# A change to a kernel

A Trainium2 kernel in raw Bass. Each change is traced through the code before it is run; then its result is given, and at the end why.

## The inputs

The reference program's inputs, by name, type and shape:

~~~text
x: float32 [8, 256, 256]
ctx_1024: float32 [8, 256, 256]
fside_Bx1xSxS2_0: float32 [8, 1, 256, 256]
L0_attn_in_proj_w: float32 [256, 1288]
L0_attn_conv_weight: float32 [768, 1, 4]
L0_attn_conv_bias: float32 [768]
L0_attn_dt_bias: float32 [8]
L0_attn_A_log: float32 [8]
L0_attn_D_param: float32 [8]
L0_attn_norm_weight: float32 [512]
L0_attn_out_proj_w: float32 [512, 256]
L0_xattn_Wq: float32 [1024, 256]
L0_xattn_Wk: float32 [1024, 256]
L0_xattn_Wv: float32 [1024, 256]
L0_xattn_Wo: float32 [256, 1024]
L0_ffn_g1: float32 [256]
L0_ffn_g2: float32 [256]
L0_ffn_wq: float32 [256, 256]
L0_ffn_wk: float32 [256, 64]
L0_ffn_wv: float32 [256, 64]
L0_ffn_wo: float32 [256, 256]
L0_ffn_gate: float32 [256, 4]
L0_ffn_w1: float32 [4, 256, 768]
L0_ffn_w2: float32 [4, 768, 256]
L0_ffn_w3: float32 [4, 256, 768]
~~~

## The kernel

This version passes the check below. Parts that the changes do not touch are left out, as marked.

~~~python
from contextlib import ExitStack
import numpy as np
import concourse.bass as bass
from concourse import mybir
F32 = mybir.dt.float32
I32 = mybir.dt.int32
FR = mybir.dt.float32r
ALU = mybir.AluOpType
ACT = mybir.ActivationFunctionType
AX_X = mybir.AxisListType.X
P = 128
B, S, D = 8, 256, 256
KD = D // P
TOK = B * S
GT = 4
NG = TOK // (P * GT)
GN = GT * P
QT = S // P
DI, NST, NH, HD, TAPS = 512, 128, 8, 64, 4
# ... lines 20 to 24 left out
XI = XH * XD
ET = XI // P
VW = XD + 1
AH, AKV, AD = 16, 4, 16
REP = AH // AKV
AQKV = (AH + 2 * AKV) * AD
AVW = AD + 1
RMS_EPS = 1.1920928955078125e-07
NE, HID = 4, 3 * D
HT = HID // P
NEG = -1e30
C_ID, C_UPTO, C_AFTER, C_CAUSAL, C_ROW, C_LOW = 0, 128, 256, 384, 640, 644
# ... lines 37 to 53 left out
def semaphores(nc, ctx, stage, names):
    return {n: ctx.enter_context(nc.semaphore(f"{stage}_{n}")) for n in names.split()}
# ... lines 56 to 58 left out
def split_matmul(pe, out, a, b, start, stop):
    (ah, al), (bh, bl) = a, b
    pe.matmul(out, ah, bl, start=start, stop=False)
    pe.matmul(out, al, bh, start=False, stop=False)
    return pe.matmul(out, ah, bh, start=False, stop=stop)
# ... lines 64 to 78 left out
def inverse_root(dve, ch, out, var, eps, tmp):
    ch.link(dve.tensor_scalar(tmp[1], var, eps, None, ALU.add))
    inverse_root_of(dve, ch, out, tmp)
# ... lines 82 to 89 left out
        ch.link(dve.scalar_tensor_tensor(out=out, in0=t, scalar=1.5, in1=out, op0=ALU.add, op1=ALU.mult))
# ... lines 91 to 98 left out
def transposes_in(pe, src, ident, banks, tiles, ready, done):
    for t in range(GT):
        pe.wait_ge(ready, t + 1)
        for k in range(tiles):
            ins = pe.transpose(banks[k][:, t * P:(t + 1) * P], src[:, t, k * P:(k + 1) * P], ident)
            if t == GT - 1:
                ins.then_inc(done, 1)
def part_high(act, out, psum, scale=None):
    if scale is None:
        return act.activation(out, psum, ACT.Copy)
    return act.activation(out, psum, ACT.Identity, scale=scale)
def part_low(dve, out, psum, high, scale=None):
    return dve.scalar_tensor_tensor(out=out, in0=psum, scalar=1.0 if scale is None else scale,
                                    in1=high.bitcast(F32), op0=ALU.mult, op1=ALU.subtract)
def load_weights(nc, ctx, I, W, K, XN, ps, stored):
# ... lines 114 to 118 left out
    with ExitStack() as own:
        st, mv, rstd, nt = (own.enter_context(nc.sbuf_tensor(f"w_{n}", shape, F32)) for n, shape in
                            (("st", [P, GT, 6]), ("mv", [P, GT, 2]), ("rstd", [P, GT]), ("nt", [P, 2, GT])))
        xn = own.enter_context(nc.sbuf_tensor("w_xn", [P, GT, D], F32))
# ... lines 123 to 159 left out
                    pool.tensor_tensor(W[n][1][:], raw[n][:], W[n][0][:].bitcast(F32), ALU.subtract).then_inc(s["low"], 1)
# ... lines 161 to 180 left out
                dve.tensor_tensor(W[n][1][:], raw[n][:], W[n][0][:].bitcast(F32), ALU.subtract).then_inc(s["low"], 1)
# ... lines 182 to 187 left out
def stage_mamba(nc, ctx, g, I, W, K, XN, XG, CX, ps, s, last):
    with ExitStack() as own:
        def sb(name, shape, dt=F32):
            return own.enter_context(nc.sbuf_tensor("a_" + name, shape, dt))
        y = sb("y", [P, GT, DI])
        st, nt = sb("st", [P, GT, 6]), sb("nt", [P, 2, GT])
        uh, ul = K["uh"], K["ul"]
# ... lines 195 to 207 left out
        ss, rs = sb("ss", [P, GT]), sb("rs", [P, GT])
        yh, yl = sb("yh", [P, GT, XT, P], FR), sb("yl", [P, GT, XT, P], FR)
        T, J, DB, YO, SM = ps[0:2], ps[2:4], ps[4:6], ps[6], ps[7]
        ZB = (YO, DB[1], T[1], DB[0])
        ident = K["const"][:, C_ID:C_ID + P]
        upto, after = K["const"][:, C_UPTO:C_UPTO + P], K["const"][:, C_AFTER:C_AFTER + P]
# ... lines 214 to 233 left out
        def _(pe):
# ... lines 235 to 289 left out
                pe.sem_inc(s["D"], 1)
# ... lines 291 to 311 left out
            def project(t):
                pe.wait_ge(s["yl"], t + 1)
                if t >= 2:
                    pe.wait_ge(s["res"], t - 1)
                for k in range(XT):
                    ins = split_matmul(pe, DB[t % 2][:, 0:D], (yh[:, t, k, :], yl[:, t, k, :]),
                                       [w[:, k, :] for w in W["wout"]], k == 0, k == XT - 1)
                ins.then_inc(s["O"], 1)
# ... lines 320 to 331 left out
        def _(act):
            act.wait_ge(s["dtp"], 1)
            act.activation(dtf, SM[0:NH, :], ACT.Copy).then_inc(s["dtf"], 1)
            for n in range(CT + 1):
                if n < CT:
# ... lines 337 to 340 left out
                    act.activation(cv[:, n % 2, :], J[n % 2][:], ACT.Identity, bias=K["tapb"][:, f:f + 1],
                                   scale=K["taps"][:, f, TAPS - 1:TAPS]).then_inc(s["cv"], 1)
# ... lines 343 to 355 left out
            def squares(t):
                act.wait_ge(s["yg"], t + 1)
                if t:
                    act.wait_ge(s["ss"], t)
                act.activation(sq, y[:, t, :], ACT.Square, accum_out=ss[:, t:t + 1]).then_inc(s["ss"], 1)
# ... lines 361 to 375 left out
        def _(dve):
            ch = Chain(dve, s["chain"])
            def convolve(n):
# ... lines 379 to 381 left out
                src = J[n % 2][:].rearrange("p (b l) -> p b l", b=2)
# ... lines 383 to 391 left out
            def activate(n):
                dve.wait_ge(s["th"], n + 1)
                dve.wait_ge(s["conv"], n + 1)
                dve.scalar_tensor_tensor(out=xs[:, ORDER[n], :], in0=th[:, n % 2, :], scalar=1.0, in1=cv[:, n % 2, :],
                                         op0=ALU.add, op1=ALU.mult).then_inc(s["xs"], 1)
# ... lines 397 to 401 left out
            dve.scalar_tensor_tensor(out=e[:], in0=r[:], scalar=-2.0, in1=v[:], op0=ALU.mult,
                                     op1=ALU.add).then_inc(s["nv"], 1)
# ... lines 404 to 425 left out
            def gates():
                for t in range(GT):
                    dve.wait_ge(s["zt"], t + 1)
                    dve.scalar_tensor_tensor(out=zg[:, t, :], in0=zg[:, t, :], scalar=1.0, in1=ZB[t][:],
                                             op0=ALU.add, op1=ALU.mult).then_inc(s["zg"], 1)
            def front(t):
# ... lines 432 to 441 left out
                dve.tensor_tensor(heads(xd[:, t % 2, :]), heads(T[t % 2][:]), wide(dt[:, t, :]), ALU.mult).then_inc(s["dx"], 1)
                dve.tensor_tensor(heads(y[:, t, :]), heads(T[t % 2][:]), wide(K["dpar"][:]), ALU.mult).then_inc(s["xd"], 1)
# ... lines 444 to 454 left out
            def mid(t):
                dve.wait_ge(s["Y"], t + 1)
                dve.wait_ge(s["xd"], t + 1)
                dve.tensor_tensor(y[:, t, :], y[:, t, :], J[t % 2][:], ALU.add).then_inc(s["y"], 1)
# ... lines 459 to 466 left out
            def low(t):
                dve.wait_ge(s["yh"], t + 1)
                part_low(dve, yl[:, t].rearrange("p k n -> p (k n)"), T[t % 2][:],
                         yh[:, t].rearrange("p k n -> p (k n)")).then_inc(s["yl"], 1)
            for i in range(GT + 1):
                if i < GT:
                    if i == 0:
                        gates()
                        dve.wait_ge(last["stored"], 48)
                    dve.wait_ge(s["xT"], i + 1)
# ... lines 477 to 483 left out
            dve.wait_ge(s["ss"], GT)
            inverse_root(dve, ch, rs[:], ss[:], 4 * DI * SSM_EPS, (nt[:, 0], nt[:, 1]))
            for t in range(GT):
                dve.wait_ge(s["O"], t + 1)
                dve.scalar_tensor_tensor(out=XG[:, t, :], in0=DB[t % 2][:, 0:D], scalar=rs[:, t:t + 1],
                                         in1=XN[:, t, :], op0=ALU.mult, op1=ALU.add).then_inc(s["res"], 1)
# ... lines 490 to 492 left out
def stage_cross(nc, ctx, g, W, K, XG, CX, ps, s, last):
    with ExitStack() as own:
        def sb(name, shape, dt=F32):
            return own.enter_context(nc.sbuf_tensor("b_" + name, shape, dt))
        st, rstd, nt = sb("st", [P, GT, 6]), sb("rstd", [P, GT]), sb("nt", [P, 2, GT])
        mv = K["moments"]
        xn = sb("xn", [P, GT, D])
        uh, ul = K["uh"], K["ul"]
# ... lines 501 to 510 left out
        ot = sb("ot", [P, GT, XI])
        PJ, S3, T2, O2 = ps[0], ps[1:4], ps[4:6], ps[6:8]
        ident = K["const"][:, C_ID:C_ID + P]
        NU = ET * 2
        NHD = 2 * NU
# ... lines 516 to 523 left out
        def _(pool):
            pool.memset(va[:, :, :, XD], 1.0).then_inc(s["ones"], 1)
        @block.tensor
        def _(pe):
            pe.wait_ge(s["cl"], 1)
            for n in range(NV):
                t, half = n // 2, n % 2
                bank = (PJ, *S3)[n % 4]
# ... lines 532 to 538 left out
            pe.wait_ge(s["ul"], KD)
            def project(j, which):
                n = 2 * j + which
                if n:
                    pe.wait_ge(s["qk"], n)
                else:
                    pe.wait_ge(s["va"], NV // 2)
                    pe.wait_ge(s["v"], NV // 2)
                w, x = (W["wq"], (uh, ul)) if which == 0 else (W["wk"], c)
                for k in range(KD):
                    ins = split_matmul(pe, PJ[:], [a[:, k, j * P:(j + 1) * P] for a in w],
                                       [a[:, k, :] for a in x], k == 0, k == KD - 1)
                ins.then_inc(s["QK"], 1)
            def scores(n):
# ... lines 553 to 556 left out
                if n >= 3:
                    pe.wait_ge(s["sm"], 2 * (n - 2))
# ... lines 559 to 562 left out
                ins.then_inc(s["S"], 1)
            def turn(n):
                pe.wait_ge(s["ex"], 2 * (n + 1))
# ... lines 566 to 571 left out
                ins.then_inc(s["T"], 1)
            def values(n):
# ... lines 574 to 583 left out
                ins.then_inc(s["PV"], 1)
            project(0, 0)
            project(0, 1)
            pe.wait_ge(s["ones"], 1)
# ... lines 588 to 602 left out
            def turn_heads(t, i):
                if t:
                    pe.wait_ge(s["ol"], 2 * t - 1 + i)
# ... lines 606 to 608 left out
                ins.then_inc(s["oT"], 1)
            def project_out(t, i):
                pe.wait_ge(s["ol"], 2 * t + i + 1)
# ... lines 612 to 616 left out
                ins.then_inc(s["R"], 1)
# ... lines 618 to 625 left out
        def _(act):
            act.activation(eh[:].rearrange("p (k n) -> p k n", k=KD), cr[:], ACT.Copy).then_inc(s["ch"], 1)
            for n in range(0, NV, 2):
                t, half, bank = n // 2, n % 2, (PJ, *S3)[n % 4]
                act.wait_ge(s["V"], n + 1)
                act.activation(va[:, t, half * 8:half * 8 + 8, 0:XD], bank[:].rearrange("p (h d) -> p h d", h=8),
                               ACT.Copy).then_inc(s["va"], 1)
            for k in range(KD):
                act.wait_ge(s["xnT"], k + 1)
                part_high(act, uh[:, k, :], T2[k][:]).then_inc(s["uh"], 1)
            def place(n):
                j, which = n // 2, n % 2
                act.wait_ge(s["QK"], n + 1)
                if j >= 2:
                    act.wait_ge(s["S"], 4 * (j - 1))
                act.activation((q, k_)[which][:, j % 2, :], PJ[:], ACT.Copy).then_inc(s["qk"], 1)
            place(0)
            place(1)
            for n in range(NHD):
                for qt in range(QT):
                    act.wait_ge(s["sm"], 2 * n + qt + 1)
                    act.activation(pp[:, n % 3, qt, :], pp[:, n % 3, qt, :], ACT.Exp, bias=nm[:, n % 4, qt:qt + 1],
                                   scale=-1.0).then_inc(s["ex"], 1)
                if n % 4 < 2 and n // 4 + 1 < ET:
                    place(2 * (n // 4 + 1) + n % 4)
            for t in range(GT):
                for i in range(2):
                    act.wait_ge(s["oT"], 2 * t + i + 1)
                    if t:
                        act.wait_ge(s["R"], 2 * t - 1 + i)
                    act.activation(o[0][:, 4 * i:4 * i + 4, :], T2[i][:].rearrange("p (k n) -> p k n", k=4),
                                   ACT.Copy).then_inc(s["oh"], 1)
        @block.vector
        def _(dve):
            ch = Chain(dve, s["chain"])
            inverse_root(dve, ch, rstd[:], mv[:, :, 1], LN_EPS, (nt[:, 0], nt[:, 1]))
            for t in range(GT):
                dve.tensor_scalar(xn[:, t, :], XG[:, t, :], mv[:, t, 0:1], rstd[:, t:t + 1],
                                  ALU.subtract, ALU.mult).then_inc(s["xn"], 1)
            dve.wait_ge(s["ch"], 1)
            dve.tensor_tensor(c[1], cr[:], c[0].bitcast(F32), ALU.subtract).then_inc(s["cl"], 1)
            for n in range(NV):
                if n % 2:
                    t, half, bank = n // 2, n % 2, (PJ, *S3)[n % 4]
                    dve.wait_ge(s["V"], n + 1)
                    dve.tensor_copy(va[:, t, half * 8:half * 8 + 8, 0:XD],
                                    bank[:].rearrange("p (h d) -> p h d", h=8)).then_inc(s["v"], 1)
            for k in range(KD):
                dve.wait_ge(s["uh"], k + 1)
                part_low(dve, ul[:, k, :], T2[k][:], uh[:, k, :]).then_inc(s["ul"], 1)
            def masked(n):
                b = n // 2 % 2
                dve.wait_ge(s["S"], n + 1)
                if n >= 3:
                    dve.wait_ge(s["T"], n - 2)
                for qt in range(QT):
                    dve.tensor_tensor_reduce(out=pp[:, n % 3, qt, :], in0=S3[n % 3][:, qt * S:(qt + 1) * S],
                                             in1=mask[:, b * QT + qt, :], scale=-1.0, scalar=3e38, op0=ALU.add,
                                             op1=ALU.min, accum_out=nm[:, n % 4, qt:qt + 1]).then_inc(s["sm"], 1)
            def place(n):
                dve.wait_ge(s["T"], n + 1)
                if n >= 2:
                    dve.wait_ge(s["PV"], n - 1)
                dve.tensor_copy(pt[:, n % 2, :], T2[n % 2][:]).then_inc(s["pt"], 1)
            def normalise(u):
                j, b = u // 2, u % 2
                dve.wait_ge(s["PV"], 2 * u + 2)
                src = O2[u % 2][:, 0:4 * VW].rearrange("p (h q d) -> p h q d", h=2, q=QT)
# ... lines 694 to 707 left out
            def add(t):
                dve.wait_ge(s["R"], 2 * t + 2)
                dve.tensor_tensor(XG[:, t, :], XG[:, t, :], O2[t % 2][:, 0:D], ALU.add).then_inc(s["res"], 1)
                dve.wait_ge(s["res"], t + 1)
                moments(dve, ch, XG[:, t, :], st[:, t, :], mv[:, t, :])
            for t in range(GT):
                for i in range(2):
                    dve.wait_ge(s["oh"], 2 * t + i + 1)
                    part_low(dve, o[1][:, 4 * i:4 * i + 4, :], T2[i][:].rearrange("p (k n) -> p k n", k=4),
                             o[0][:, 4 * i:4 * i + 4, :]).then_inc(s["ol"], 1)
# ... lines 718 to 721 left out
def stage_attention(nc, ctx, g, I, W, K, XN, XG, scratch, ps, s, last):
    with ExitStack() as own:
        def sb(name, shape, dt=F32):
            return own.enter_context(nc.sbuf_tensor("c_" + name, shape, dt))
        parts = sb("parts", [P, 2 * KD * GN], FR)
        qs = parts[:].rearrange("p (t g c d) -> p t g c d", t=GT, g=AKV, c=2)
        oh, ol = (x.rearrange("p (k n) -> p k n", k=KD) for x in (parts[:, 0:KD * GN], parts[:, KD * GN:2 * KD * GN]))
        st, mvn, rstn = sb("st", [P, GT, 6]), sb("mvn", [P, GT, 2]), sb("rstn", [P, GT])
        nt, nt2, roots = sb("nt", [P, 2, GT]), sb("nt2", [P, 2, 2, GT]), sb("roots", [P, 2, GT])
        rstd, scale = roots[:, 0], roots[:, 1]
        mv = K["moments"]
        ln = sb("ln", [P, GT, D])
        xr = sb("xr", [P, GT, D])
        sq, ss, rs = sb("sq", [P, D]), sb("ss", [P, GT]), sb("rs", [P, GT])
        uh, ul = K["uh"], K["ul"]
        NR, HALF = AH + AKV, AD // 2
        ra, rb = sb("ra", [P, 2, NR * AD]), sb("rb", [P, 2, NR * AD])
        rot = sb("rot", [P, 2, NR * AD])
        ks = sb("ks", [P, GT, AKV, 2, AD], FR)
        v = sb("v", [P, GT, AKV, AVW])
        qv = sb("qv", [P, 2, REP, GN], FR)
        kv = sb("kv", [P, 2, 2, GN], FR)
        qb = rot[:].rearrange("p a b -> p (a b)")[:, 0:GN]
        kT = sb("kT", [P, GN], FR)
        repeat = sb("repeat", [P, 2 * AKV, 2 * REP, AD], FR)
        NB = 3
        pp = sb("pp", [P, 4, NB * P])
        nm = sb("nm", [P, 4, QT])
        pt = sb("pt", [P, 4, NB * P])
        rc = sb("rc", [P, 2, 2 * QT])
        ot = sb("ot", [P, GT, AH * AD])
# ... lines 753 to 762 stand in the diff
        def _(sp):
            sp.dma_start(XN[:], I["x"][(g + 1) % NG]).then_inc(s["next_x"], 16)
# ... lines 765 to 771 stand in the diff
        def _(pool):
            pool.memset(v[:, :, :, AD], 1.0).then_inc(s["ones"], 1)
            pool.tensor_copy(repeat[:], identr.bitcast(F32).rearrange("p (a d) -> p a d", d=AD).unsqueeze(2)
                             .to_broadcast([P, 2 * AKV, 2 * REP, AD])).then_inc(s["repeat"], 1)
            for t in range(GT):
                pool.wait_ge(s["qkh"], 2 * t + 2)
                q = rot[:, t % 2, 0:AH * AD].rearrange("p (g d) -> p g d", g=AKV)
                k = rot[:, t % 2, AH * AD:NR * AD].rearrange("p (g d) -> p g d", g=AKV)
                pool.tensor_tensor(qs[:, t, :, 1, :], q, qs[:, t, :, 0, :].bitcast(F32), ALU.subtract).then_inc(s["qkl"], 1)
                pool.tensor_tensor(ks[:, t, :, 1, :], k, ks[:, t, :, 0, :].bitcast(F32), ALU.subtract).then_inc(s["qkl"], 1)
            for m in range(AKV):
                pool.wait_ge(s["built"], 3 * m + 1)
# ... lines 784 to 790 stand in the diff
            transposes_in(pe, xr, ident, TB, KD, s["xr"], s["xT"])
            pe.wait_ge(s["ul"], KD)
            for t in range(GT):
                for k in range(KD):
                    ins = split_matmul(pe, ps[t][:, 0:AQKV], (uh[:, k, t * P:(t + 1) * P], ul[:, k, t * P:(t + 1) * P]),
                                       [w[:, k, :] for w in W["aqkv"]], k == 0, k == KD - 1)
                ins.then_inc(s["QKV"], 1)
# ... lines 798 to 818 stand in the diff
                    at, w = (b * QT + qt) * P, (qt + 1) * P
                    for part in range(2):
                        ins = pe.matmul(SB[n % 3][:, qt * P:qt * P + w], qv[:, m % 2, r, at:at + P],
                                        kv[:, m % 2, part, b * S:b * S + w], start=part == 0, stop=part == 1)
                ins.then_inc(s["S"], 1)
            def turn(n):
                pe.wait_ge(s["ex"], 2 * (n + 1))
                if n >= 2:
                    pe.wait_ge((s["pta"], s["ptv"])[n % 2], n // 2)
                for i in range(NB):
                    ins = pe.transpose(TB[n % 2][:, i * P:(i + 1) * P], pp[:, n % 4, i * P:(i + 1) * P], ident)
                ins.then_inc(s["T"], 1)
            def values(n):
                u, hp = n // 2, n % 2
                b = where(n)[1]
                pe.wait_ge((s["pta"], s["ptv"])[n % 2], n // 2 + 1)
                if hp == 0 and u >= 2:
                    pe.wait_ge(s["o"], u - 1)
                for qt, i, kt in ((0, 0, 0), (1, 1, 0), (1, 2, 1)):
                    at = (hp * QT + qt) * AKV * AVW
                    ins = pe.matmul(OB[u % 2][:, at:at + AKV * AVW], pt[:, n % 4, i * P:(i + 1) * P],
                                    v[:, b * QT + kt].rearrange("p a b -> p (a b)"), start=kt == 0, stop=kt == qt)
                ins.then_inc(s["PV"], 1)
# ... lines 842 to 847 stand in the diff
            for i in range(3):
                build(i)
            scores(0)
            scores(1)
            for n in range(NHD + 1):
                if n + 2 < NHD:
                    scores(n + 2)
                if n < NHD:
                    turn(n)
                if n >= 1:
                    values(n - 1)
                if n % PER in (0, 2, 4) and n // PER + 1 < AKV:
                    build(3 * (n // PER + 1) + n % PER // 2)
                if n in NEXT:
                    k = NEXT.index(n)
                    if k == 0:
                        pe.wait_ge(s["built"], 3 * AKV)
                        pe.wait_ge(s["xn"], GT)
                    else:
                        pe.wait_ge(s["nl"], k)
# ... lines 868 to 882 stand in the diff
                act.wait_ge(s["xT"], k + 1)
                part_high(act, uh[:, k, :], TB[k][:], K["g1"][:, k:k + 1]).then_inc(s["uh"], 1)
            for t in range(GT):
                act.wait_ge(s["rot"], t + 1)
                q = rot[:, t % 2, 0:AH * AD].rearrange("p (g d) -> p g d", g=AKV)
                k = rot[:, t % 2, AH * AD:NR * AD].rearrange("p (g d) -> p g d", g=AKV)
                act.activation(qs[:, t, :, 0, :], q, ACT.Copy).then_inc(s["qkh"], 1)
# ... lines 890 to 904 stand in the diff
            for i in range(3):
                built(i)
            for n in range(NHD + 1):
                if n < NHD:
                    act.wait_ge(s["sm"], 2 * n + 1)
                    act.activation(pp[:, n % 4, 0:P], pp[:, n % 4, 0:P], ACT.Exp, bias=nm[:, n % 4, 0:1],
                                   scale=-1.0).then_inc(s["ex"], 1)
                    act.wait_ge(s["sm"], 2 * n + 2)
                    act.activation(pp[:, n % 4, P:NB * P], pp[:, n % 4, P:NB * P], ACT.Exp, bias=nm[:, n % 4, 1:2],
                                   scale=-1.0).then_inc(s["ex"], 1)
                if n >= 1 and n % 2:
                    place = n - 1
                    act.wait_ge(s["T"], place + 1)
                    if place >= 4:
                        act.wait_ge(s["PV"], place - 3)
                    act.activation(pt[:, place % 4, :], TB[place % 2][:, 0:NB * P], ACT.Copy).then_inc(s["pta"], 1)
                if n % PER in (1, 3, 5) and n // PER + 1 < AKV:
                    built(3 * (n // PER + 1) + n % PER // 2)
                if n - 2 in NEXT:
# ... lines 924 to 940 stand in the diff
            tmp = (nt[:, 0], nt[:, 1])
            ch.link(dve.tensor_scalar(nt2[:, 1, 0], mv[:, :, 1], LN_EPS, None, ALU.add))
            ch.link(dve.scalar_tensor_tensor(out=nt2[:, 1, 1], in0=nt2[:, 1, 0], scalar=RMS_EPS, in1=mv[:, :, 1],
                                             op0=ALU.mult, op1=ALU.add))
            inverse_root_of(dve, ch, roots[:], (nt2[:, 0], nt2[:, 1]))
            for t in range(GT):
                dve.tensor_scalar(xr[:, t, :], XG[:, t, :], mv[:, t, 0:1], scale[:, t:t + 1],
                                  ALU.subtract, ALU.mult).then_inc(s["xr"], 1)
            for t in range(GT):
                dve.tensor_scalar(ln[:, t, :], XG[:, t, :], mv[:, t, 0:1], rstd[:, t:t + 1],
                                  ALU.subtract, ALU.mult).then_inc(s["ln"], 1)
            for k in range(KD):
                dve.wait_ge(s["uh"], k + 1)
                part_low(dve, ul[:, k, :], TB[k][:], uh[:, k, :], K["g1"][:, k:k + 1]).then_inc(s["ul"], 1)
            def halves(ap):
                return ap.rearrange("p (h c d) -> p h c d", c=2, d=HALF)
            def table(t, i):
                return K["rope"][:, t % QT, i, :].unsqueeze(1).to_broadcast([P, NR, HALF])
            for t in range(GT):
                dve.wait_ge(s["QKV"], t + 1)
                src, a, b = halves(ps[t][:, 0:NR * AD]), halves(ra[:, t % 2]), halves(rb[:, t % 2])
                if t >= 2:
                    dve.wait_ge(s["rot"], t - 1)
                ch.then(dve.tensor_tensor(a, src, K["rope"][:, t % QT, 0, :].unsqueeze(1).unsqueeze(1)
                                          .to_broadcast([P, NR, 2, HALF]), ALU.mult))
                ch.then(dve.tensor_tensor(b[:, :, 0], src[:, :, 1], table(t, 1), ALU.mult))
                ch.then(dve.tensor_tensor(b[:, :, 1], src[:, :, 0], table(t, 2), ALU.mult))
                ch.then(dve.tensor_copy(v[:, t, :, 0:AD],
                                        ps[t][:, NR * AD:AQKV].rearrange("p (h d) -> p h d", d=AD)))
                ch.sync()
                if t >= 2:
                    dve.wait_ge(s["qkl"], 2 * (t - 1))
                dve.tensor_tensor(rot[:, t % 2, :], ra[:, t % 2, :], rb[:, t % 2, :], ALU.add).then_inc(s["rot"], 1)
            def masked(n):
                dve.wait_ge(s["S"], n + 1)
                if n >= 4:
                    dve.wait_ge(s["T"], n - 3)
                for qt in range(QT):
                    w = slice(qt * P, qt * P + (qt + 1) * P)
                    dve.tensor_tensor_reduce(out=pp[:, n % 4, w], in0=SB[n % 3][:, w], in1=causal[:, (QT - 1 - qt) * P:QT * P],
                                             scale=-AD ** -0.5, scalar=3e38, op0=ALU.add, op1=ALU.min,
                                             accum_out=nm[:, n % 4, qt:qt + 1]).then_inc(s["sm"], 1)
            def place(n):
                dve.wait_ge(s["T"], n + 1)
                if n >= 4:
                    dve.wait_ge(s["PV"], n - 3)
                dve.tensor_copy(pt[:, n % 4, :], TB[n % 2][:, 0:NB * P]).then_inc(s["ptv"], 1)
            def normalise(u):
                m, b, r = where(2 * u)
                h = m * REP + r
                dve.wait_ge(s["PV"], 2 * u + 2)
                src = OB[u % 2][:, 0:2 * QT * AKV * AVW].rearrange("p (h q d) -> p h q d", h=2, q=QT)
                o = rc[:, u % 2].rearrange("p (h q) -> p h q", h=2)
                ch.link(dve.reciprocal(o, src[:, :, :, m * AVW + AD]))
                dve.tensor_tensor(ot[:, b * QT:(b + 1) * QT, h * AD:(h + 2) * AD].rearrange("p q (h d) -> p h q d", h=2),
                                  src[:, :, :, m * AVW:m * AVW + AD],
                                  o.unsqueeze(3).to_broadcast([P, 2, QT, AD]), ALU.mult).then_inc(s["o"], 1)
            dve.wait_ge(s["next_x"], 16)
            normed(dve, ch, xr, XN, st, mvn, rstn, nt, s["xn"])
            for n in range(NHD + 3):
                if n < NHD:
                    masked(n)
                if n - 3 in NEXT:
                    k = NEXT.index(n - 3)
                    dve.wait_ge(s["nh"], k + 1)
                    part_low(dve, ul[:, k, :], BB[:], uh[:, k, :]).then_inc(s["nl"], 1)
                if 1 <= n <= NHD and (n - 1) % 2:
# ... lines 1008 to 1031 stand in the diff
        def sb(name, shape, dt=F32):
            return own.enter_context(nc.sbuf_tensor("e_" + name, shape, dt))
        acc = sb("acc", [P, NG, GT, D])
        yh, yl = sb("yh", [P, NG, KD, GN], FR), sb("yl", [P, NG, KD, GN], FR)
        comb = sb("comb", [P, NG, GT, NE])
        now = sb("now", [P, NG, GT, 2])
        raw = [sb("raw1", [P, KD, HID]), sb("raw3", [P, KD, HID]), sb("raw2", [P, HT, D])]
        weights = [[(sb(f"{n}_high{j}", shape, FR), sb(f"{n}_low{j}", shape, FR)) for n, shape in
                    (("w1", [P, KD, HID]), ("w3", [P, KD, HID]), ("w2", [P, HT, D]))] for j in range(2)]
        U1, U3, DN = ps[0:2], ps[2:4], ps[4:8]
        ident = K["const"][:, C_ID:C_ID + P]
        low_of = K["const"][:, C_LOW:C_LOW + NE * NE].rearrange("p (e j) -> p e j", e=NE)
        NT = NG * GT
        acc_in = ctx.enter_context(nc.semaphore("e_acc_in"))
        y_in = (s["y_in_0"], s["y_in_1"])
        with ExitStack() as own_gate:
            def sg(name, shape, dt=F32):
                return own_gate.enter_context(nc.sbuf_tensor("g_" + name, shape, dt))
            graw, gh, gl = sg("raw", [P, KD, NE]), sg("high", [P, KD, NE], FR), sg("low", [P, KD, NE], FR)
            lgf = sg("lgf", [NE, NG, GN])
            lg, ex, rank, tmp = (sg(n, [P, NT, NE]) for n in "lg ex rank tmp".split())
            mx, sm = sg("mx", [P, NT]), sg("sm", [P, NT])
            gt, eq = sg("gt", [P, NT, NE, NE]), sg("eq", [P, NT, NE, NE])
            block = own_gate.enter_context(nc.Block())
            @block.sync
            def _(sp):
                sp.dma_start(graw[:], I["gate"]).then_inc(s["gate_in"], 16)
                sp.wait_ge(stored, 48)
                for half in range(2):
                    g = slice(half * NG // 2, (half + 1) * NG // 2)
                    for t, src in ((yh, scratch["h"]), (yl, scratch["l"])):
                        sp.dma_start(t[:, g].bitcast(F32).rearrange("p g a b -> p g (a b)"),
                                     src[g].rearrange("g p a b -> p g (a b)")).then_inc(y_in[half], 16)
# ... lines 1065 to 1067 left out
            def _(act):
                for t, src in zip(raw, (I["w1"], I["w3"], I["w2"])):
                    act.dma_start(t[:], src[0]).then_inc(s["raw_in"], 16)
                act.wait_ge(s["gate_in"], 16)
                act.activation(gh[:], graw[:], ACT.Copy).then_inc(s["gh"], 1)
                act.wait_ge(s["raw_in"], 48)
                for i in range(3):
                    act.activation(weights[0][i][0][:], raw[i][:], ACT.Copy).then_inc(s["fh"], 1)
                for g in range(NG):
                    act.wait_ge(s["G"], g + 1)
                    act.activation(lgf[:, g, :], ps[g][0:NE, :], ACT.Copy).then_inc(s["lgf"], 1)
                act.wait_ge(s["lgm"], 1)
                act.activation(ex[:], ex[:], ACT.Exp).then_inc(s["gex"], 1)
# ... lines 1081 to 1097 left out
            def _(dve):
# ... lines 1099 to 1108 left out
                dve.tensor_tensor(ex[:], lg[:], mx[:].unsqueeze(2).to_broadcast([P, NT, NE]), ALU.subtract).then_inc(s["lgm"], 1)
# ... lines 1110 to 1128 left out
        with nc.Fori(0, NE // PAIR) as e:
            with nc.Block() as block:
                @block.sync
                def _(sp):
                    for j in range(PAIR):
                        for i, (t, src) in enumerate(zip(raw, sources)):
                            if j:
                                sp.wait_ge(s["wl"], i + 1)
                            sp.dma_start(t[:], src[(e * PAIR + 1 + j) % NE]).then_inc(s["next"], 16)
                    sp.wait_ge(s["next"], PAIR * 48)
# ... lines 1139 to 1145 left out
                def high(act, n):
                    G, m = n // HT, n % HT
                    act.wait_ge(s["p"], n + 1)
                    if G >= 2:
                        act.wait_ge(s["D"], GT * (G - 1))
                    act.activation(hh[:, G % 2, m, :], p3[:, n % 2, :], ACT.Copy).then_inc(s["hh"], 1)
                @block.scalar
                def _(act):
                    for n in range(PAIR * NH_):
# ... lines 1155 to 1158 left out
                        act.activation(th[:, n % 2, :], U1[n % 2][:], ACT.Tanh, scale=0.5).then_inc(s["th"], 1)
                        if n >= 1:
                            high(act, n - 1)
                        if n % NH_ in SPLIT:
# ... lines 1163 to 1165 left out
                            if j and i == 0:
                                act.wait_ge(s["D"], NG * GT)
                            act.activation(weights[1 - j][i][0][:], raw[i][:], ACT.Copy).then_inc(s["wh"], 1)
                    high(act, PAIR * NH_ - 1)
                @block.vector
                def _(dve):
                    dve.tensor_copy(now[:], comb[:, :, :, bass.ds(e * PAIR, PAIR)]).then_inc(s["now"], 1)
                    dve.wait_ge(s["now"], 1)
                    def hidden(n):
# ... lines 1175 to 1177 left out
                        dve.scalar_tensor_tensor(out=th[:, n % 2, :], in0=th[:, n % 2, :], scalar=1.0, in1=U1[n % 2][:],
                                                 op0=ALU.add, op1=ALU.mult).then_inc(s["q"], 1)
                        dve.wait_ge(s["q"], n + 1)
                        dve.tensor_tensor(p3[:, n % 2, :], th[:, n % 2, :], U3[n % 2][:], ALU.mult).then_inc(s["p"], 1)
                    def low(n):
                        G, m = n // HT, n % HT
                        dve.wait_ge(s["hh"], n + 1)
                        dve.tensor_tensor(hl[:, G % 2, m, :], p3[:, n % 2, :], hh[:, G % 2, m, :].bitcast(F32),
                                          ALU.subtract).then_inc(s["hl"], 1)
                    def add(G):
                        j, g = G // NG, G % NG
                        if j:
                            dve.wait_ge(s["acc"], GT * (G - NG + 1))
                        elif g == 0:
                            dve.wait_ge(acc_in, 16)
                        for t in range(GT):
                            dve.wait_ge(s["D"], G * GT + t + 1)
                            dve.scalar_tensor_tensor(out=acc[:, g, t, :], in0=DN[t][:, 0:D], scalar=now[:, g, t, j:j + 1],
                                                     in1=acc[:, g, t, :], op0=ALU.mult, op1=ALU.add).then_inc(s["acc"], 1)
# ... lines 1197 to 1206 left out
                def _(pe):
                    def up(n):
# ... lines 1209 to 1214 left out
                        for w, bank in ((w1, U1[n % 2]), (w3, U3[n % 2])):
                            for k in range(KD):
                                ins = split_matmul(pe, bank[:], [x[:, k, m * P:(m + 1) * P] for x in w],
                                                   (yh[:, g, k, :], yl[:, g, k, :]), k == 0, k == KD - 1)
                        ins.then_inc(s["U"], 1)
                    def down(G):
                        w2 = weights[G // NG][2]
                        pe.wait_ge(s["hl"], HT * (G + 1))
                        for t in range(GT):
                            if G:
                                pe.wait_ge(s["acc"], GT * (G - 1) + t + 1)
                            for m in range(HT):
                                ins = split_matmul(pe, DN[t][:, 0:D], (hh[:, G % 2, m, t * P:(t + 1) * P],
                                                                       hl[:, G % 2, m, t * P:(t + 1) * P]),
                                                   [x[:, m, :] for x in w2], m == 0, m == HT - 1)
                            ins.then_inc(s["D"], 1)
                    for n in range(PAIR * NH_):
                        up(n)
                        if n % HT == 1 and n // HT >= 1:
                            down(n // HT - 1)
                    down(PAIR * NG - 1)
            with nc.Block() as block:
                @block.sync
                def _(sp):
                    clear(sp, s)
        with nc.Block() as block:
            @block.sync
            def _(sp):
                sp.dma_start(out.rearrange("(g t p) d -> p g t d", p=P, t=GT), acc[:]).then_inc(s["out"], 16)
                sp.wait_ge(s["out"], 16)
# ... lines 1245 to 1251 stand in the diff
    with ExitStack() as ctx:
        def sb(name, shape, dt=F32):
            return ctx.enter_context(nc.sbuf_tensor(name, shape, dt))
        ps = [ctx.enter_context(nc.psum_tensor(f"bank{i}", [P, 512], F32)) for i in range(8)]
        K = {"const": sb("const", [P, C_N])}
        scratch = dict(
            res=nc.dram_tensor("residual", (NG, P, GT, D), F32, kind="Internal").ap(),
            h=nc.dram_tensor("x2_high", (NG, P, KD, GN), F32, kind="Internal").ap(),
            l=nc.dram_tensor("x2_low", (NG, P, KD, GN), F32, kind="Internal").ap())
        sC = semaphores(nc, ctx, "c", SEM_C)
        with ExitStack() as attn:
            sA = semaphores(nc, attn, "a", SEM_A)
            sB = semaphores(nc, attn, "b", SEM_B)
            def sb(name, shape, dt=F32):
                return attn.enter_context(nc.sbuf_tensor(name, shape, dt))
            K["rope"], K["taps"], K["tapb"], K["nw"] = sb("rope", [P, QT, 3, AD // 2]), sb("taps", [P, CT, TAPS]), sb("tapb", [P, CT]), sb("nw", [P, XT])
            K["moments"] = sb("moments", [P, GT, 2])
            K["uh"], K["ul"] = sb("uh", [P, KD, GN], FR), sb("ul", [P, KD, GN], FR)
            K["identr"] = sb("identr", [P, P], FR)
            K["g1"], K["g2"] = sb("g1", [P, KD]), sb("g2", [P, KD])
            K["dtb"], K["alog"], K["A"], K["dpar"] = sb("dtb", [P, NH]), sb("alog", [P, NH]), sb("A", [P, NH]), sb("dpar", [P, NH])
            W = {}
            for n, shape in (("win", [P, KD, PROJ]), ("wout", [P, XT, D]), ("wq", [P, KD, XI]), ("wk", [P, KD, XI]),
                             ("wv", [P, KD, XI]), ("wo", [P, ET, D]), ("aqkv", [P, KD, AQKV]), ("awo", [P, KD, D])):
                W[n] = (sb(n + "_high", shape, FR), sb(n + "_low", shape, FR))
            XN, XG = sb("XN", [P, GT, D]), sb("XG", [P, GT, D])
            CX = sb("context", [P, KD, GN]), sb("mask", [P, GT, S])
            load_weights(nc, ctx, I, W, K, XN, ps, sC["stored"])
# ... lines 1280 to 1285 left out
def kernel(x, ctx_1024, fside_Bx1xSxS2_0, L0_attn_in_proj_w, L0_attn_conv_weight, L0_attn_conv_bias, L0_attn_dt_bias,
# ... lines 1287 to 1292 left out
    def rows(w):
        w = _np.asarray(w)
        return w.reshape(w.shape[0] // P, P, -1).transpose(1, 0, 2)
# ... lines 1296 to 1317 left out
    I = {n: nc.dram_tensor(f"in_{n}", a.shape, F32, kind="ExternalInput").ap()
                           for n, a in ((n, arrays[f"in_{n}"]) for n in laid)}
# ... lines 1320 to 1323 left out
~~~

## The check

Each version is built for the chip and then run in the instruction-level simulator with its race detector on. The run must end, and the outputs must be finite and agree with the reference within bounds. A version can fail by a data race, a semaphore race, a deadlock, NaN or inf, wrong values, a read of memory that it has not written, or a refusal by the build. The simulator fills memory that was never written with NaN and refuses most reads of bytes that still belong to an earlier tile.

## Change 1, to the kernel above

~~~diff
--- before.py
+++ after.py
@@ -753,10 +753,19 @@
         ident, identr = K["const"][:, C_ID:C_ID + P], K["identr"][:]
         causal = K["const"][:, C_CAUSAL:C_CAUSAL + QT * P]
         BB, SB, TB, OB = ps[0], ps[1:4], ps[4:6], ps[6:8]
+        RB = (*SB, OB[0])
         NHD = 2 * AH
         PER = 2 * REP
         NEXT = (NHD - 12, NHD - 8)
         block = own.enter_context(nc.Block())
+        FIRST = 2
+        BANKS = (BB, OB[0], OB[1])
+        def rows(r):
+            return K["const"][:, C_ROW + r:C_ROW + r + 1]
+        def half(t, hf):
+            return t[:, :, hf * 2 * P:(hf + 1) * 2 * P]
+        def turned(bank):
+            return bank[:].rearrange("p (k n) -> p k n", k=KD)
         def where(n):
             return n // PER, n % PER // REP, n % REP
         @block.sync
@@ -765,7 +774,7 @@
             clear(sp, last)
             sp.wait_ge(s["xh"], GT)
             sp.dma_start(scratch["res"][g], XG[:]).then_inc(s["stored"], 16)
-            sp.wait_ge(s["l2"], KD)
+            sp.wait_ge(s["l2"], 2 * KD)
             sp.dma_start(scratch["h"][g], oh.bitcast(F32)).then_inc(s["stored"], 16)
             sp.dma_start(scratch["l"][g], ol.bitcast(F32)).then_inc(s["stored"], 16)
         @block.gpsimd
@@ -784,7 +793,9 @@
                 if m >= 2:
                     pool.wait_ge(s["S"], PER * (m - 1))
                 for r in range(REP):
-                    pool.tensor_scalar(qv[:, m % 2, r, :], qb, K["const"][:, C_ROW + r:C_ROW + r + 1], None,
+                    if m == 0 and r < FIRST:
+                        continue
+                    pool.tensor_scalar(qv[:, m % 2, r, :], qb, rows(r), None,
                                        ALU.mult).then_inc(s["qv"], 1)
         @block.tensor
         def _(pe):
@@ -798,21 +809,24 @@
             pe.wait_ge(s["qkl"], 2 * GT)
             def build(i):
                 m, what = i // 3, i % 3
-                if i:
+                bank = BANKS[i] if i < 3 else BB
+                if i >= 3:
                     pe.wait_ge(s["built"], i)
                 if what:
-                    pe.matmul(BB[:], repeat[:, 2 * m + what - 1].rearrange("p a d -> p (a d)"), kT[:], start=True,
+                    pe.matmul(bank[:], repeat[:, 2 * m + what - 1].rearrange("p a d -> p (a d)"), kT[:], start=True,
                               stop=True).then_inc(s["B"], 1)
                     return
                 for t in range(GT):
-                    ins = pe.transpose(BB[:, t * P:(t + 1) * P].bitcast(FR), qs[:, t, m].rearrange("p a b -> p (a b)"), identr)
+                    ins = pe.transpose(bank[:, t * P:(t + 1) * P].bitcast(FR), qs[:, t, m].rearrange("p a b -> p (a b)"), identr)
                 ins.then_inc(s["B"], 1)
             def scores(n):
                 m, b, r = where(n)
                 if n % PER == 0:
                     pe.wait_ge(s["built"], 3 * m + 3)
-                if n % PER < REP:
-                    pe.wait_ge(s["qv"], REP * m + r + 1)
+                if n == 0:
+                    pe.wait_ge(s["qva"], FIRST)
+                if n % PER < REP and n >= FIRST:
+                    pe.wait_ge(s["qv"], REP * m + r + 1 - FIRST)
                 if n >= 3:
                     pe.wait_ge(s["sm"], 2 * (n - 2))
                 for qt in range(QT):
@@ -842,6 +856,12 @@
             for t in range(GT):
                 ins = pe.transpose(SB[2][:, t * P:(t + 1) * P].bitcast(FR), ks[:, t].rearrange("p g c d -> p (g c d)"), identr)
             ins.then_inc(s["kB"], 1)
+            def turn_half(hf, src, bank, done):
+                for k in range(KD):
+                    for t in range(QT):
+                        ins = pe.transpose(bank[:, (k * QT + t) * P:(k * QT + t + 1) * P],
+                                           src[:, hf * QT + t, k * P:(k + 1) * P], ident)
+                ins.then_inc(done, 1)
             pe.wait_ge(s["ones"], 1)
             pe.wait_ge(s["repeat"], 1)
             pe.wait_ge(s["kT"], 1)
@@ -868,15 +888,25 @@
                     for t in range(GT):
                         ins = pe.transpose(BB[:, t * P:(t + 1) * P], xr[:, t, k * P:(k + 1) * P], ident)
                     ins.then_inc(s["xnT"], 1)
-            pe.wait_ge(s["o"], NHD // 2)
-            transposes_in(pe, ot, ident, TB, KD, s["o"], s["oT"])
-            pe.wait_ge(s["ol"], KD)
-            for t in range(GT):
+                if n == NHD - 2:
+                    pe.wait_ge(s["o"], (NHD - REP) // 2)
+                    turn_half(0, ot, BB, s["oT"])
+            def project(t):
+                pe.wait_ge(s["ol"], t // QT + 1)
                 for k in range(KD):
-                    ins = split_matmul(pe, ps[t][:, 0:D], (oh[:, k, t * P:(t + 1) * P], ol[:, k, t * P:(t + 1) * P]),
+                    ins = split_matmul(pe, RB[t][:, 0:D], (oh[:, k, t * P:(t + 1) * P], ol[:, k, t * P:(t + 1) * P]),
                                        [w[:, k, :] for w in W["awo"]], k == 0, k == KD - 1)
                 ins.then_inc(s["R"], 1)
-            transposes_in(pe, xr, ident, TB, KD, s["xr2"], s["x2T"])
+            pe.wait_ge(s["sm"], 2 * NHD)
+            project(0)
+            project(1)
+            pe.wait_ge(s["o"], NHD // 2)
+            turn_half(1, ot, TB[0], s["oT"])
+            project(2)
+            project(3)
+            for hf in range(2):
+                pe.wait_ge(s["xr2"], QT * (hf + 1))
+                turn_half(hf, xr, TB[1 - hf], s["x2T"])
         @block.scalar
         def _(act):
             for k in range(KD):
@@ -890,15 +920,19 @@
                 act.activation(ks[:, t, :, 0, :], k, ACT.Copy).then_inc(s["qkh"], 1)
             def built(i):
                 m, what = i // 3, i % 3
+                bank = BANKS[i] if i < 3 else BB
                 act.wait_ge(s["B"], i + 1)
                 if what == 0:
                     if m:
-                        act.wait_ge(s["qv"], REP * m)
-                    ins = act.activation(qb, BB[:], ACT.Copy)
+                        act.wait_ge(s["qv"], REP * m - FIRST)
+                    else:
+                        for r in range(FIRST):
+                            act.activation(qv[:, 0, r, :], bank[:], ACT.Copy, scale=rows(r)).then_inc(s["qva"], 1)
+                    ins = act.activation(qb, bank[:], ACT.Copy)
                 else:
                     if m >= 2:
                         act.wait_ge(s["S"], PER * (m - 1))
-                    ins = act.activation(kv[:, m % 2, what - 1, :], BB[:], ACT.Copy)
+                    ins = act.activation(kv[:, m % 2, what - 1, :], bank[:], ACT.Copy)
                 ins.then_inc(s["built"], 1)
             act.wait_ge(s["kB"], 1)
             act.activation(kT[:], SB[2][:], ACT.Copy).then_inc(s["kT"], 1)
@@ -924,17 +958,24 @@
                     k = NEXT.index(n - 2)
                     act.wait_ge(s["xnT"], k + 1)
                     part_high(act, uh[:, k, :], BB[:]).then_inc(s["nh"], 1)
-            for k in range(KD):
-                act.wait_ge(s["oT"], k + 1)
-                part_high(act, oh[:, k, :], TB[k][:]).then_inc(s["oh"], 1)
-            for t in range(GT):
+                if n == NHD - 1:
+                    act.wait_ge(s["oT"], 1)
+                    part_high(act, half(oh, 0), turned(BB)).then_inc(s["oh"], 1)
+            def squares(t):
                 act.wait_ge(s["h"], t + 1)
                 if t:
                     act.wait_ge(s["ss"], t)
                 act.activation(sq[:], ln[:, t, :], ACT.Square, accum_out=ss[:, t:t + 1]).then_inc(s["ss"], 1)
-            for k in range(KD):
-                act.wait_ge(s["x2T"], k + 1)
-                part_high(act, oh[:, k, :], TB[k][:], K["g2"][:, k:k + 1]).then_inc(s["h2"], 1)
+            squares(0)
+            act.wait_ge(s["oT"], 2)
+            part_high(act, half(oh, 1), turned(TB[0])).then_inc(s["oh"], 1)
+            for t in range(1, GT):
+                squares(t)
+            act.wait_ge(s["R"], GT)
+            for hf in range(2):
+                act.wait_ge(s["x2T"], hf + 1)
+                for k in range(KD):
+                    part_high(act, half(oh, hf)[:, k, :], turned(TB[1 - hf])[:, k, :], K["g2"][:, k:k + 1]).then_inc(s["h2"], 1)
         @block.vector
         def _(dve):
             ch = Chain(dve, s["chain"])
@@ -1008,24 +1049,42 @@
                     place(n - 1)
                 if n >= 3 and n % 2:
                     normalise((n - 3) // 2)
-            for k in range(KD):
-                dve.wait_ge(s["oh"], k + 1)
-                part_low(dve, ol[:, k, :], TB[k][:], oh[:, k, :]).then_inc(s["ol"], 1)
-            for t in range(GT):
+                if n == NHD:
+                    dve.wait_ge(s["oh"], 1)
+                    part_low(dve, half(ol, 0), turned(BB), half(oh, 0)).then_inc(s["ol"], 1)
+            def add(t):
                 dve.wait_ge(s["R"], t + 1)
                 dve.wait_ge(s["ln"], t + 1)
-                dve.tensor_tensor(ln[:, t, :], ln[:, t, :], ps[t][:, 0:D], ALU.add).then_inc(s["h"], 1)
-            for t in range(GT):
+                dve.tensor_tensor(ln[:, t, :], ln[:, t, :], RB[t][:, 0:D], ALU.add).then_inc(s["h"], 1)
+            def add_x(t):
                 dve.wait_ge(s["h"], t + 1)
                 dve.tensor_tensor(XG[:, t, :], XG[:, t, :], ln[:, t, :], ALU.add).then_inc(s["xh"], 1)
-            dve.wait_ge(s["ss"], GT)
-            inverse_root(dve, ch, rs[:], ss[:], D * RMS_EPS, tmp)
-            for t in range(GT):
-                dve.tensor_scalar(xr[:, t, :], ln[:, t, :], rs[:, t:t + 1], float(D) ** 0.5,
-                                  ALU.mult, ALU.mult).then_inc(s["xr2"], 1)
-            for k in range(KD):
-                dve.wait_ge(s["h2"], k + 1)
-                part_low(dve, ol[:, k, :], TB[k][:], oh[:, k, :], K["g2"][:, k:k + 1]).then_inc(s["l2"], 1)
+            def norm(hf):
+                dve.wait_ge(s["ss"], QT * (hf + 1))
+                two = slice(hf * QT, (hf + 1) * QT)
+                inverse_root(dve, ch, rs[:, two], ss[:, two], D * RMS_EPS, (nt[:, 0, two], nt[:, 1, two]))
+                for t in range(hf * QT, (hf + 1) * QT):
+                    dve.tensor_scalar(xr[:, t, :], ln[:, t, :], rs[:, t:t + 1], float(D) ** 0.5,
+                                      ALU.mult, ALU.mult).then_inc(s["xr2"], 1)
+            def low(hf):
+                dve.wait_ge(s["h2"], (hf + 1) * KD)
+                for k in range(KD):
+                    part_low(dve, half(ol, hf)[:, k, :], turned(TB[1 - hf])[:, k, :], half(oh, hf)[:, k, :],
+                             K["g2"][:, k:k + 1]).then_inc(s["l2"], 1)
+            add(0)
+            add(1)
+            dve.wait_ge(s["oh"], 2)
+            part_low(dve, half(ol, 1), turned(TB[0]), half(oh, 1)).then_inc(s["ol"], 1)
+            norm(0)
+            add(2)
+            add_x(0)
+            add(3)
+            add_x(1)
+            norm(1)
+            low(0)
+            add_x(2)
+            add_x(3)
+            low(1)
             ch.sync()
 def stage_experts(nc, ctx, I, K, scratch, out, ps, s, stored):
     with ExitStack() as own:
@@ -1245,7 +1304,7 @@
 SEM_A = ("next_ctx next_mask dtp dtf dtT J cv conv th xs Z zt zg nv e a chain av D Dhalf L small dec SM "
          "xT dx xd M xdd Y y YO yo yg ss yT yh yl O res")
 SEM_B = "ones cl v V xn xnT uh ul qk QK sm S ex pt T o PV ol oT oh res R ch va chain"
-SEM_C = ("qv xn xnT nh nl repeat kB kT next_x xh stored l2 ones qkh qkl xr xT ul uh QKV rot built B sm S ex pta ptv T o PV oT ol R xr2 x2T ln ss "
+SEM_C = ("qva qv xn xnT nh nl repeat kB kT next_x xh stored l2 ones qkh qkl xr xT ul uh QKV rot built B sm S ex pta ptv T o PV oT ol R xr2 x2T ln ss "
          "oh h h2 chain")
 SEM_E = ("fh gate_in y_in_0 y_in_1 raw_in gh gl G lgf GT lgm gex chain next now wh wl U th q p hh hl D acc out")
 def decoder_layer(nc, I, out):
~~~

### Trace

1. Hunks in order.
 - Setup: `RB` = ps1, ps2, ps3, ps6; `BANKS` = ps0, ps6, ps7; `FIRST` = 2; helpers `rows`, `half`, `turned`.
 - Sync: the `l2` wait becomes 4.
 - Pool: skips `qv` rows 0 and 1 of m=0.
 - PE `build`/`scores`: the first three builds use separate banks; `qva` is new; `qv` counts drop by 2.
 - PE `turn_half`: transposes two token tiles into one bank.
 - PE tail: half 0 of `ot` is turned at n=30 into ps0; projections go to `RB`; half 1 goes to ps4; `xr` goes to ps5, then ps4.
 - ACT `built`: writes two `qv` rows from PSUM.
 - ACT tail: per-half highs, `squares`, `h2` four times.
 - DVE tail: `ol` low 0 at n=32, then add/norm/low by halves.
 - `SEM_C` gains `qva`.
 Constants: NHD=32, PER=8, REP=4, NEXT=(20,24), KD=QT=2, GT=4.

2. Do the early builds overwrite a bank still in use? `build(0)` writes ps0, used by the QKV product of t=0. PE has passed `pe.wait_ge(s["qkl"], 2 * GT)`, which needs every `rot`, and `rot` follows `ch.sync()` after the DVE reads of `ps[t]`. ps6 and ps7 have no printed use in this stage before then. `build(3)` is back in ps0 and waits `built` 3. `values(0)` and `values(2)` first write ps6 and ps7, after `scores(0)` on PE, which waits `built` 3, so ACT has read both. The previous stage's use of ps6 lies behind its own Block.

3. `qv` counts. Pool increments 2 times for m=0 (r=2,3), then 4 per m. `scores` waits `REP * m + r + 1 - FIRST`: n=2 gives 1, n=3 gives 2, n=8 (m=1, r=0) gives 3, n=27 (m=3, r=3) gives 14. The total is 14. n=0 waits `qva` 2 and n=1 follows on the same queue. ACT's `built` for m=1 waits 2, for m=3 waits 10: all reads of the old `qb`. `qv` slot 0 is rewritten by Pool at m=2 after `S` 8, behind the ACT writes through `qva`, PE and `S`.

4. Is `act.activation(qv[:, 0, r, :], bank[:], ACT.Copy, scale=rows(r))` legal? `rows(r)` is a [P,1] fp32 slice of `const`, the same one Pool multiplied by. The kernel's `part_high` picks `ACT.Identity` when a scale is given, so Copy with a pointer scale is new among the printed lines. The Trainium skill's ScalarE page says an ACTIVATE computes func(scale * in + bias) and that scale may be a per-partition pointer; its table page mentions special operand handling for the Copy id without stating a ban. Source PSUM and destination SBUF are allowed. The output is float32r, a dtype ACT already writes in `kv`. Nothing printed refuses it, and the product equals the old Pool product. This remains a small risk for the build.

5. Does `qb` overwrite live `rot` data? ACT writes `qb` after `B` 1, which follows `qkl` 8, so Pool's subtractions are over. Pool's m=0 read waits `built` 1, attached to the `qb` write. Closed there.

6. Half 0 at PE n=30. `pe.wait_ge(s["o"], 14)` covers u=0..13, pairs n=0..27. With m=3, n=24..27 is b=0, so all of tiles 0 and 1 are written. `normalise(14)` and `(15)` write tiles 2 and 3, disjoint from `turn_half(0)`'s reads. ps0's last readers were ACT `nh` 2 and the DVE `part_low` at DVE n=27 (n-3=24). `o` 14 comes from DVE n=29, later on that in-order queue, and that DVE read itself waited `nh` 2. No direct `nl` 2 wait is needed.

7. Can the three loops block each other?
 - PE n=30: `turn(30)` needs `ex` 62, hence `masked(30)`, which DVE issues after `normalise(13)`; `values(29)` needs `ptv` 15 from DVE n=30. Neither depends on `oT`.
 - ACT n=31: exps 31, then place 30 (`pta` 16), then waits `oT` 1, signalled at PE n=30.
 - PE n=31: `turn(31)` needs `ex` 64; `values(30)` needs `pta` 16; both precede ACT's new wait.
 - DVE n=32: `place(31)` needs `T` 32, then `oh` 1.
 - PE n=32: `values(31)` needs `ptv` 16, given before the DVE `oh` wait.
 - DVE n=33: `normalise(15)` needs `PV` 32.
 No cycle.

8. `oh`/`ol` alias `qs` through `parts`. The last `qs` read is `build(9)` at PE n=16, before `oT` 1 at n=30; Pool's and ACT's uses preceded `qkl` 8. The aliasing is safe.

9. Projections. `sm` 64 means DVE has read every score bank, so ps1 and ps2 are free. `project(0)` and `(1)` wait `ol` 1. `o` 16 then frees ps6 (`normalise(14)`), and `turn_half(1)` goes to ps4, whose last reader was ACT place 30, known through `pta` 16. `project(2)` and `(3)` wait `ol` 2 and write ps3 and ps6. The reader uses `RB[t][:, 0:D]`, the same banks and columns. Each starts with `k == 0`, whose first matmul clears the bank's bits.

10. Tail order. DVE `add(0)` takes `R` 1; ACT `squares(0)` takes `h` 1, then `oT` 2 and `oh` 2. DVE does `add(1)`, `part_low` (`ol` 2), then `norm(0)` with `ss` 2; ACT supplies `squares(1)` from `h` 2. `add(2)`, `add(3)` take `R` 3, 4; `squares(2)`, `(3)` follow; `norm(1)` takes `ss` 4. ACT then waits `R` 4, available since `ol` was 2. PE's `xr2` 2 comes from `norm(0)`, 4 from `norm(1)`. All waits are met.

11. Second use of ps4 and ps5. `turn_half(0, xr, TB[1])` follows `ptv` 16, so DVE has read ps5. `turn_half(1, xr, TB[0])` follows `ol` 2, so both ps4 readers are done. ACT reads `TB[1 - hf]`, matching. DVE `low(0)` waits `h2` 2, after ACT's second read of ps5; ACT then reads ps4 while DVE reads ps5: different banks. The same holds for `low(1)` with `h2` 4.

12. Could `oh` or `ol` be overwritten while PE projects? ACT waits `R` 4 before its second writes, and `low` waits `h2`, which inherits it. ACT's half-1 write waits `oT` 2, which follows `project(1)` on PE; DVE's half-1 `ol` write follows `add(1)`.

13. Indices. `turn_half` puts (k, t) at column (2k+t)*128; `turned` views 2 by 256; `half` takes columns hf*256..+256 of each k. Token tile hf*2+t therefore lands at `oh[:, k, (hf*2+t)*128]`, where `project` and the store expect it. `norm` slices `rs`, `ss`, `nt` to [P,2] consistently. `inverse_root_of` is partly left out; it takes any matching shape in the printed calls.

14. Does Sync wait long enough? `l2` rises by 2 per half to 4, the waited value. `xh` reaches 4 from `add_x(0..3)`, and each waits `h`. `norm` rewrites `xr` only after DVE saw `nh` 2, past PE's transposes. The body of `clear` is left out; `qva` sits in the same dictionary as the others.

15. Weighing: no unmatched count, shared bank or cycle was found. The riskiest new access is ps0 at n=30, closed by `pe.wait_ge(s["o"], (NHD - REP) // 2)` after the n=27 DVE read. The remaining doubt is the pointer scale with `ACT.Copy`. The forecast is a pass.

Verdict before the run: it passes the check (chance of passing: 86 in 100).

### Result

The version passed the check.

## Why change 1 passed

A near version failed with a data race:

~~~text
PsumBankConflict: PSUM bank conflict (core 0): DVE READ(bank5) and the earlier Activation READ(bank5) both use PSUM bank 5, partitions 0-31, and nothing orders them: the earlier instruction is Activation instruction #270 and engine DVE is only synchronized with Activation instructions through #269.
Prior Instruction I-3288 : ACT Activation out=[dt.float32r@c_parts_set+512:[[2048, 128], [1, 256]]] in=[dt.float32@bank5_set+256:[[512, 128], [1, 256]], 0, dt.float32@g2_set+1:[[2, 128], [1, 1]], 0] func=ActivationFunctionType.Identity  update:S[c_h2]++1
[cut]
~~~

From that version to this one:

~~~diff
--- before.py
+++ after.py
@@ -1068,6 +1068,6 @@
                                       ALU.mult, ALU.mult).then_inc(s["xr2"], 1)
             def low(hf):
+                dve.wait_ge(s["h2"], (hf + 1) * KD)
                 for k in range(KD):
-                    dve.wait_ge(s["h2"], hf * KD + k + 1)
                     part_low(dve, half(ol, hf)[:, k, :], turned(TB[1 - hf])[:, k, :], half(oh, hf)[:, k, :],
                              K["g2"][:, k:k + 1]).then_inc(s["l2"], 1)
~~~

The easiest place to break is the last use of the transposed `xr`. Earlier each `k` had its own bank, `TB[k]`, so waiting for `h2` to reach `k + 1` before reading `TB[k]` was enough. Now `turn_half(hf, xr, TB[1 - hf], s["x2T"])` puts both `k` slices of a half into one bank, and ACT reads that bank twice, once per `k`. In `low(hf)`, `dve.wait_ge(s["h2"], (hf + 1) * KD)` stands before the loop, so DVE starts only after ACT's second read: 2 for half 0, 4 for half 1.

The near version waited `hf * KD + k + 1` inside the loop. At `hf` 0, `k` 0 that is 1. DVE could then read bank5 while ACT's `k` 1 read was still running. The message says this: Activation #270 reads `bank5_set+256` with scale `g2_set+1`, and DVE is synchronized only through #269. The columns differ, but the bank and partitions are the same.

The deciding rule is in both the message and the Trainium skill's PSUM page: two engines on one bank and quadrant collide, reads against reads included. While DVE works on half 0 in `TB[1]`, ACT may already read half 1, but that is in `TB[0]`.

The trace in hindsight. The forecast was right. Step 11 decided it: "`low(0)` waits `h2` 2, after ACT's second read of ps5", with 4 for `low(1)`. Step 15 ranked ps0 at n=30 as the riskiest access, while the near run broke at ps5.

Recounts agree: `qv` totals 2 + 12 = 14, `o` reaches 14 at DVE n=29, and `l2` ends at 4.

The pass settles step 4's doubt about the build taking `ACT.Copy` with a pointer scale; on a chip it is not run. Step 2's remark on the previous stage's Block, step 13's on `inverse_root_of` and step 14's on `clear` lean on left-out lines.

To carry over. When a change packs tiles that had a PSUM bank each into the same quadrants of one bank, recheck every per-tile wait between two engines: unless the first engine's later accesses to the bank are themselves ordered behind the second engine's, the second engine must wait for the first engine's last access to the bank, even if both only read and their columns differ.
